# Retimed startup and steady-state schedule of the CIN tower: first field sums, x2 evacuation, second-tile gathers and first field copy

A Trainium2 kernel in raw Bass, reviewed for correctness before it was run.

## The reference

~~~python
import numpy as np
import jax
import jax.numpy as jnp
def _softmax(x, axis=-1):
    return jax.nn.softmax(x, axis=axis)
def _gelu(x):
    return jax.nn.gelu(x, approximate=True)
def _silu(x):
    return jax.nn.silu(x)
def _sigmoid(x):
    return jax.nn.sigmoid(x)
def _layernorm(x, axis=-1, eps=1e-05):
    m = jnp.mean(x, axis=axis, keepdims=True)
    v = jnp.var(x, axis=axis, keepdims=True)
    return (x - m) / jnp.sqrt(v + eps)
def _scatter_add(tgt, idx, src, axis=0):
    return tgt.at[idx].add(src)
def _segment_sum(src, seg, n):
    return jax.ops.segment_sum(src, seg, n)
kernel_name = 'mk_dlrm_tower_d1_rec_r8_18cb6b'
def setup_inputs(seed: int=0):
    np.random.seed(seed)
    _w = jnp.asarray
    def _rec_inputs():
        import jax
        import jax.numpy as jnp
        _tk = jax.random.key(seed)
        dense_ctx = jax.random.normal(jax.random.fold_in(_tk, 190), (2048, 16), jnp.float32)
        ids = jnp.stack([jax.random.randint(jax.random.fold_in(_tk, 200 + f), (2048,), 0, v, jnp.int32) for f, v in enumerate([125000, 12500, 1000, 1000, 12500, 1250, 125000, 12500, 1000, 1250, 1250, 1000, 1250, 1250, 1250, 125000, 1000, 125000, 1250, 12500, 12500, 1000, 1000, 12500, 125000, 12500, 1250, 1250, 1000, 125000, 1000, 12500])], axis=1)
        tbl_0 = 0.05 * jax.random.normal(jax.random.fold_in(_tk, 500 + 0), (125000, 16), jnp.float32)
        tbl_1 = 0.05 * jax.random.normal(jax.random.fold_in(_tk, 500 + 1), (12500, 16), jnp.float32)
        tbl_2 = 0.05 * jax.random.normal(jax.random.fold_in(_tk, 500 + 2), (1000, 16), jnp.float32)
        tbl_3 = 0.05 * jax.random.normal(jax.random.fold_in(_tk, 500 + 3), (1000, 16), jnp.float32)
        tbl_4 = 0.05 * jax.random.normal(jax.random.fold_in(_tk, 500 + 4), (12500, 16), jnp.float32)
        tbl_5 = 0.05 * jax.random.normal(jax.random.fold_in(_tk, 500 + 5), (1250, 16), jnp.float32)
        tbl_6 = 0.05 * jax.random.normal(jax.random.fold_in(_tk, 500 + 6), (125000, 16), jnp.float32)
        tbl_7 = 0.05 * jax.random.normal(jax.random.fold_in(_tk, 500 + 7), (12500, 16), jnp.float32)
        tbl_8 = 0.05 * jax.random.normal(jax.random.fold_in(_tk, 500 + 8), (1000, 16), jnp.float32)
        tbl_9 = 0.05 * jax.random.normal(jax.random.fold_in(_tk, 500 + 9), (1250, 16), jnp.float32)
        tbl_10 = 0.05 * jax.random.normal(jax.random.fold_in(_tk, 500 + 10), (1250, 16), jnp.float32)
        tbl_11 = 0.05 * jax.random.normal(jax.random.fold_in(_tk, 500 + 11), (1000, 16), jnp.float32)
        tbl_12 = 0.05 * jax.random.normal(jax.random.fold_in(_tk, 500 + 12), (1250, 16), jnp.float32)
        tbl_13 = 0.05 * jax.random.normal(jax.random.fold_in(_tk, 500 + 13), (1250, 16), jnp.float32)
        tbl_14 = 0.05 * jax.random.normal(jax.random.fold_in(_tk, 500 + 14), (1250, 16), jnp.float32)
        tbl_15 = 0.05 * jax.random.normal(jax.random.fold_in(_tk, 500 + 15), (125000, 16), jnp.float32)
        tbl_16 = 0.05 * jax.random.normal(jax.random.fold_in(_tk, 500 + 16), (1000, 16), jnp.float32)
        tbl_17 = 0.05 * jax.random.normal(jax.random.fold_in(_tk, 500 + 17), (125000, 16), jnp.float32)
        tbl_18 = 0.05 * jax.random.normal(jax.random.fold_in(_tk, 500 + 18), (1250, 16), jnp.float32)
        tbl_19 = 0.05 * jax.random.normal(jax.random.fold_in(_tk, 500 + 19), (12500, 16), jnp.float32)
        tbl_20 = 0.05 * jax.random.normal(jax.random.fold_in(_tk, 500 + 20), (12500, 16), jnp.float32)
        tbl_21 = 0.05 * jax.random.normal(jax.random.fold_in(_tk, 500 + 21), (1000, 16), jnp.float32)
        tbl_22 = 0.05 * jax.random.normal(jax.random.fold_in(_tk, 500 + 22), (1000, 16), jnp.float32)
        tbl_23 = 0.05 * jax.random.normal(jax.random.fold_in(_tk, 500 + 23), (12500, 16), jnp.float32)
        tbl_24 = 0.05 * jax.random.normal(jax.random.fold_in(_tk, 500 + 24), (125000, 16), jnp.float32)
        tbl_25 = 0.05 * jax.random.normal(jax.random.fold_in(_tk, 500 + 25), (12500, 16), jnp.float32)
        tbl_26 = 0.05 * jax.random.normal(jax.random.fold_in(_tk, 500 + 26), (1250, 16), jnp.float32)
        tbl_27 = 0.05 * jax.random.normal(jax.random.fold_in(_tk, 500 + 27), (1250, 16), jnp.float32)
        tbl_28 = 0.05 * jax.random.normal(jax.random.fold_in(_tk, 500 + 28), (1000, 16), jnp.float32)
        tbl_29 = 0.05 * jax.random.normal(jax.random.fold_in(_tk, 500 + 29), (125000, 16), jnp.float32)
        tbl_30 = 0.05 * jax.random.normal(jax.random.fold_in(_tk, 500 + 30), (1000, 16), jnp.float32)
        tbl_31 = 0.05 * jax.random.normal(jax.random.fold_in(_tk, 500 + 31), (12500, 16), jnp.float32)
        _rk = jax.random.fold_in(_tk, 7)
        W_top1 = 0.0693375 * jax.random.normal(jax.random.fold_in(_tk, 801), (208, 512), jnp.float32)
        W_top2 = 0.0441942 * jax.random.normal(jax.random.fold_in(_tk, 802), (512, 256), jnp.float32)
        W_top3 = 0.0625 * jax.random.normal(jax.random.fold_in(_tk, 803), (256, 1), jnp.float32)
        b_top1 = jnp.zeros((512,), jnp.float32)
        b_top2 = jnp.zeros((256,), jnp.float32)
        return (dense_ctx, ids, tbl_0, tbl_1, tbl_2, tbl_3, tbl_4, tbl_5, tbl_6, tbl_7, tbl_8, tbl_9, tbl_10, tbl_11, tbl_12, tbl_13, tbl_14, tbl_15, tbl_16, tbl_17, tbl_18, tbl_19, tbl_20, tbl_21, tbl_22, tbl_23, tbl_24, tbl_25, tbl_26, tbl_27, tbl_28, tbl_29, tbl_30, tbl_31, W_top1, b_top1, W_top2, b_top2, W_top3)
    dense_ctx, ids, tbl_0, tbl_1, tbl_2, tbl_3, tbl_4, tbl_5, tbl_6, tbl_7, tbl_8, tbl_9, tbl_10, tbl_11, tbl_12, tbl_13, tbl_14, tbl_15, tbl_16, tbl_17, tbl_18, tbl_19, tbl_20, tbl_21, tbl_22, tbl_23, tbl_24, tbl_25, tbl_26, tbl_27, tbl_28, tbl_29, tbl_30, tbl_31, W_top1, b_top1, W_top2, b_top2, W_top3 = _rec_inputs()
    def _L0_rec_setup():
        import jax, jax.numpy as jnp
        import numpy as np
        B, M, D = (2048, 32, 16)
        LAYERS = [64, 64, 64]
        key = jax.random.key(seed)
        ks = jax.random.split(key, 4)
        inp = {'embeddings': jax.random.normal(ks[0], (B, M, D), dtype=jnp.float32)}
        hk_1 = M
        for i, hk in enumerate(LAYERS):
            scale = (2.0 / (M * hk_1 + hk)) ** 0.5
            inp[f'W{i}'] = jax.random.normal(ks[i + 1], (M, hk_1, hk), dtype=jnp.float32) * scale
            hk_1 = hk
        return inp
    _L0_rec_all = _L0_rec_setup()
    _L0_rec_in = {k: v for k, v in _L0_rec_all.items() if k in ('W0', 'W1', 'W2')}
    del _L0_rec_all
    return {'dense_ctx': dense_ctx, 'ids': ids, 'tbl_0': tbl_0, 'tbl_1': tbl_1, 'tbl_2': tbl_2, 'tbl_3': tbl_3, 'tbl_4': tbl_4, 'tbl_5': tbl_5, 'tbl_6': tbl_6, 'tbl_7': tbl_7, 'tbl_8': tbl_8, 'tbl_9': tbl_9, 'tbl_10': tbl_10, 'tbl_11': tbl_11, 'tbl_12': tbl_12, 'tbl_13': tbl_13, 'tbl_14': tbl_14, 'tbl_15': tbl_15, 'tbl_16': tbl_16, 'tbl_17': tbl_17, 'tbl_18': tbl_18, 'tbl_19': tbl_19, 'tbl_20': tbl_20, 'tbl_21': tbl_21, 'tbl_22': tbl_22, 'tbl_23': tbl_23, 'tbl_24': tbl_24, 'tbl_25': tbl_25, 'tbl_26': tbl_26, 'tbl_27': tbl_27, 'tbl_28': tbl_28, 'tbl_29': tbl_29, 'tbl_30': tbl_30, 'tbl_31': tbl_31, 'W_top1': W_top1, 'b_top1': b_top1, 'W_top2': W_top2, 'b_top2': b_top2, 'W_top3': W_top3, 'L0_rec_W0': _L0_rec_in['W0'], 'L0_rec_W1': _L0_rec_in['W1'], 'L0_rec_W2': _L0_rec_in['W2']}
def reference(dense_ctx, ids, tbl_0, tbl_1, tbl_2, tbl_3, tbl_4, tbl_5, tbl_6, tbl_7, tbl_8, tbl_9, tbl_10, tbl_11, tbl_12, tbl_13, tbl_14, tbl_15, tbl_16, tbl_17, tbl_18, tbl_19, tbl_20, tbl_21, tbl_22, tbl_23, tbl_24, tbl_25, tbl_26, tbl_27, tbl_28, tbl_29, tbl_30, tbl_31, W_top1, b_top1, W_top2, b_top2, W_top3, L0_rec_W0, L0_rec_W1, L0_rec_W2):
    import jax
    import jax.numpy as jnp
    def _L0_rec_ref(embeddings, W0, W1, W2):
        import jax, jax.numpy as jnp
        import numpy as np
        B, M, D = (2048, 32, 16)
        LAYERS = [64, 64, 64]
        x0 = embeddings
        xk = x0
        outs = []
        for W in (W0, W1, W2):
            xk = jax.nn.relu(jnp.einsum('bmd,bhd,mhk->bkd', x0, xk, W))
            outs.append(jnp.sum(xk, axis=2))
        return jnp.concatenate(outs, axis=1)
    e = jnp.stack([tbl_0[ids[:, 0]], tbl_1[ids[:, 1]], tbl_2[ids[:, 2]], tbl_3[ids[:, 3]], tbl_4[ids[:, 4]], tbl_5[ids[:, 5]], tbl_6[ids[:, 6]], tbl_7[ids[:, 7]], tbl_8[ids[:, 8]], tbl_9[ids[:, 9]], tbl_10[ids[:, 10]], tbl_11[ids[:, 11]], tbl_12[ids[:, 12]], tbl_13[ids[:, 13]], tbl_14[ids[:, 14]], tbl_15[ids[:, 15]], tbl_16[ids[:, 16]], tbl_17[ids[:, 17]], tbl_18[ids[:, 18]], tbl_19[ids[:, 19]], tbl_20[ids[:, 20]], tbl_21[ids[:, 21]], tbl_22[ids[:, 22]], tbl_23[ids[:, 23]], tbl_24[ids[:, 24]], tbl_25[ids[:, 25]], tbl_26[ids[:, 26]], tbl_27[ids[:, 27]], tbl_28[ids[:, 28]], tbl_29[ids[:, 29]], tbl_30[ids[:, 30]], tbl_31[ids[:, 31]]], axis=1)
    z = _L0_rec_ref(e, L0_rec_W0, L0_rec_W1, L0_rec_W2)
    z = z.reshape(z.shape[0], -1)
    h = jnp.concatenate([z, dense_ctx], axis=1)
    h = jnp.maximum(h @ W_top1 + b_top1, 0.0)
    h = jnp.maximum(h @ W_top2 + b_top2, 0.0)
    y = h @ W_top3
    return y
_drawn_inputs = setup_inputs
def setup_inputs(seed=0):
    import zlib
    import numpy as np
    out = dict(_drawn_inputs(seed))
    spreads = {'b_top1': (0.0, 2.0), 'b_top2': (0.0, 0.8)}
    factors = {'tbl_0': 8.0,
     'tbl_1': 8.0,
     'tbl_2': 8.0,
     'tbl_3': 8.0,
     'tbl_4': 8.0,
     'tbl_5': 8.0,
     'tbl_6': 8.0,
     'tbl_7': 8.0,
     'tbl_8': 8.0,
     'tbl_9': 8.0,
     'tbl_10': 8.0,
     'tbl_11': 8.0,
     'tbl_12': 8.0,
     'tbl_13': 8.0,
     'tbl_14': 8.0,
     'tbl_15': 8.0,
     'tbl_16': 8.0,
     'tbl_17': 8.0,
     'tbl_18': 8.0,
     'tbl_19': 8.0,
     'tbl_20': 8.0,
     'tbl_21': 8.0,
     'tbl_22': 8.0,
     'tbl_23': 8.0,
     'tbl_24': 8.0,
     'tbl_25': 8.0,
     'tbl_26': 8.0,
     'tbl_27': 8.0,
     'tbl_28': 8.0,
     'tbl_29': 8.0,
     'tbl_30': 8.0,
     'tbl_31': 8.0,
     'L0_rec_W0': 3.395,
     'L0_rec_W1': 8.0,
     'L0_rec_W2': 8.0,
     'dense_ctx': 7.29}
    for name, (base, spread) in spreads.items():
        noise = np.random.default_rng([zlib.crc32(name.encode()), seed]).standard_normal(out[name].shape)
        drawn = base * np.exp(spread * noise) if base else spread * noise
        out[name] = jnp.asarray(drawn.astype(out[name].dtype))
    for name, factor in factors.items():
        out[name] = (out[name] * factor).astype(out[name].dtype)
    return out
~~~

## The kernel before

This version passed the check below.

~~~python
from contextlib import ExitStack
import concourse.bass as bass
import numpy as np
from concourse import mybir
FP32 = mybir.dt.float32
BF16 = mybir.dt.bfloat16
I32 = mybir.dt.int32
U32 = mybir.dt.uint32
ACT = mybir.ActivationFunctionType
ALU = mybir.AluOpType
AXIS = mybir.AxisListType
B, M, D, K = 2048, 32, 16, 64
NB = 128
BT = B // NB
BLK = 512
BLOCKS = B * D // BLK
PAIRS = BLOCKS // 2
H1, H2, ND = 512, 256, 16
ST = 5
GT = 4
UNITS = BLOCKS * GT
OFF = 6
LAST = UNITS + OFF
KEPT = 10
PARTS = [(1, 32, 96), (0, 0, 32), (0, 96, 128)]
BUFS = {1: 3, 2: 2}
MADE = GT
EARLY = 24
WARM = 16
TURN_AT = {1: (1, 3), 2: (2, 0), 4: (0, 0)}
SUMS_AT = {1: [(2, 1), (4, 0), (4, 3), (5, 1), (5, 3)], 2: [(2, 2), (3, 1), (4, 0), (4, 3), (5, 2)]}
L0_AT = {1: [(4, 1), (4, 3), (5, 1), (5, 3), (6, 1)], 2: [(3, 3), (4, 1), (4, 3), (5, 2), (6, 0)]}
X1_AT = {1: (6, 2), 2: (6, 2)}
for later in range(3, PAIRS):
    TURN_AT.setdefault(later, (-1, 1))
    SUMS_AT[later] = [(0, 2) if later == 4 else (0, 0), (1, 1), (2, 2), (4, 0), (4, 3)]
    L0_AT[later] = [(3, 0), (3, 2), (4, 2), (5, 0), (5, 2)]
    X1_AT[later] = (6, 0)
def places(table):
    at = {}
    for p, where in table.items():
        for t, (o, i) in enumerate(where if isinstance(where, list) else [where]):
            at[8 * (p - 1) + o, i] = (p, t)
    return at
TURNS, SUMS, L0S, X1S = (places(table) for table in (TURN_AT, SUMS_AT, L0_AT, X1_AT))
SPLIT_AT = {1: (8, 8), 2: (4, 5)}
for later in range(3, BT):
    SPLIT_AT[later] = (1, 4)
MID_TILE = {1: 2}
PIECES = 9
GROUPS = [(2 * g, 2) for g in range(7)] + [(14, 1), (15, 1)]
LAST_GROUP = len(GROUPS) - 1
WIDEST = 2 * NB
def pieces_at():
    at = {}
    for g, (first, tiles) in enumerate(GROUPS[:-1]):
        ready = 16 * (first + tiles - 1) + 31
        for q in range(PIECES):
            if g < LAST_GROUP - 2:
                at[ready + (4 * q if q < 8 else 30), 2] = (g, q)
            elif g == LAST_GROUP - 2:
                at[ready + q, 2] = (g, q)
            else:
                at[ready - 5 + q, 2] = (g, q)
    return at
PIECES_AT = pieces_at()
HALF = BLK // 2
X2S = {(4 * s + (OFF - 1 if s else OFF - 2), 0): s for s in range(BLOCKS)}
def halved(layer, s):
    return (layer, s) in ((1, 0), (2, BLOCKS - 1))
def tower(nc, dense_t, ids, tables, w_top1, b_top1, w_top2, b_top2, w_top3, w0_pairs, w0_all, w1, w2,
          sel_sums, identity, x0_rows, out):
    with ExitStack() as ctx:
        def sb(name, shape, dt=FP32):
            return ctx.enter_context(nc.sbuf_tensor(name, shape, dt))
        def pb(name, shape):
            return ctx.enter_context(nc.psum_tensor(name, shape, FP32))
        def sem(name):
            return ctx.enter_context(nc.semaphore(name))
        ident_b = sb("ident_b", [128, 128], BF16)
        sums = sb("sums", [128, ST, 128], BF16)
        u = sb("u", [128, ST + 1, K])
        wk = {1: sb("w1s", [128, 16, K]), 2: sb("w2s", [128, 16, K])}
        wt_a = sb("wt_a", [128, H1])
        wt_b = sb("wt_b", [K + ND + 1, H1])
        wt2 = sb("wt2", [128, H1 // 128, H2])
        wt3 = sb("wt3", [128, H2 // 128])
        bt2 = sb("bt2", [128, H2 // 128])
        idx = sb("idx", [128, BT, M], I32)
        emb = [sb(f"emb{i}", [128, M, D]) for i in range(2)]
        parts = sb("parts", [128, D, 4, M], BF16)
        rest = sb("rest", [128, D, M])
        x0 = [sb(f"x0_{i}", [128, 2, BLK], BF16) for i in range(2)]
        sq = [sb(f"sq{i}", [128, 2, BLK]) for i in range(2)]
        prod = {l: sb(f"prod{l}", [128, BUFS[l], GT, BLK]) for l in (1, 2)}
        kept = sb("kept", [128, KEPT, GT, BLK])
        zin = sb("zin", [128, 6, BLK])
        x3f = sb("x3f", [128, 4, BLK])
        x3 = x3f[0:K, :, :]
        fields = [x3f[96:128, 2 * i:2 * i + 2, :] for i in range(2)]
        z12 = sb("z12", [128, 2, WIDEST])
        z3d = sb("z3d", [K + ND + 1, 2, WIDEST])
        h1 = sb("h1", [128, H1 // 128, WIDEST])
        h2 = sb("h2", [128, H2 // 128, WIDEST])
        y = sb("y", [128, BT])
        y_last = sb("y_last", [1, NB])
        rows = MADE * GT
        flat = prod[1][:, :, :, :].rearrange("p a b n -> p (a b n)")
        pairs_in = flat[:, 0:2 * (ST + 1) * K].rearrange("p (a t k) -> p a t k", a=2, t=ST + 1)
        at = 2 * (ST + 1) * K
        all_in = flat[0:M, at:at + 2 * M * K].rearrange("p (m k) -> p m k", k=K)
        at += 2 * M * K
        wsum = flat[0:M, at:at + K]
        at += K
        ident = flat[:, at:at + 128]
        flat = prod[2][:, :, :, :].rearrange("p a b n -> p (a b n)")
        sums_raw = flat[:, 0:ST * 128].rearrange("p (t c) -> p t c", c=128)
        twice = flat[:, ST * 128:ST * 128 + (ST + 1) * K].rearrange("p (t k) -> p t k", k=K)
        pick = flat[:, 1024:1024 + rows * 64].bitcast(BF16).rearrange("p (b c) -> p b c", c=128)
        xp1 = pb("xp1", [128, BLK])
        accs = pb("accs", [128, 2, BLK])
        acc0 = pb("acc0", [128, BLK])
        wide = pb("wide", [128, 2, BLK])
        xe = pb("xe", [128, 2, BLK])
        xp = {1: xp1[:, :], 2: xe[:, 0, :]}
        exch = xe[:, 1, :]
        s_ids0 = sem("ids_first_loaded")
        s_ids = sem("ids_loaded")
        s_const = sem("consts_loaded")
        s_w0 = sem("w0_loaded")
        s_w12 = sem("w12_loaded")
        s_wtop = sem("wtop_loaded")
        s_early = sem("early_fields_gathered")
        s_gather = [sem(f"gathered{i}") for i in range(2)]
        s_sel = sem("selectors_ready")
        s_dense = [sem(f"dense_loaded{i}") for i in range(2)]
        s_wadd = sem("w0_added")
        s_u = sem("u_ready")
        s_pick = sem("row_selectors_ready")
        s_zero = sem("fourth_place_zero")
        s_high0 = sem("first_high_ready")
        s_rest0 = sem("first_rest_ready")
        s_mid0 = sem("first_middle_ready")
        s_low0 = sem("first_low_ready")
        s_turn0 = sem("first_turned")
        s_x0a = sem("first_block_turned_copied")
        s_x0b = sem("second_block_turned_copied")
        s_sum0 = sem("first_sums_ready")
        s_sq0 = sem("first_squares_ready")
        s_made = sem("row_made")
        s_madea = sem("row_kept_by_act")
        s_madeb = sem("row_kept_by_dve")
        s_high = sem("high_ready")
        s_rest = sem("rest_ready")
        s_mid = sem("middle_ready")
        s_low = sem("low_ready")
        s_wide = sem("wide_ready")
        s_took = sem("wide_taken")
        s_fields0 = sem("first_fields_copied")
        s_l0 = sem("l0_tile_done")
        s_fields = sem("fields_copied")
        s_stored = [sem(f"fields_stored{i}") for i in range(2)]
        s_kept = [sem(f"rows_kept{i}") for i in range(KEPT)]
        s_prod = {1: sem("prod1_ready"), 2: sem("prod2_ready")}
        s_done = {1: sem("unit1_done"), 2: sem("unit2_done")}
        s_x = {1: sem("x1_ready"), 2: sem("x2_ready")}
        s_xz = {1: sem("x1_taken"), 2: sem("x2_taken"), 3: sem("x3_taken")}
        s_zp = sem("z12_pair_added")
        s_zt = sem("z12_folding")
        s_z12 = sem("z12_ready")
        s_z3p = sem("z3_pair_added")
        s_z3t = sem("z3_folding")
        s_z3 = sem("z3_ready")
        s_z3l = sem("z3_last_folding")
        s_ev = sem("event_ready")
        s_taken = sem("event_taken")
        s_out = sem("out_stored")
        sum_banks = [wide, xe, accs, xe, accs]
        row_banks = [wide[:, 0, :], wide[:, 1, :], xe[:, 0, :], xe[:, 1, :], accs[:, 1, :]]
        by_dve = (1, 3)
        early, late = slice(0, EARLY), slice(EARLY, M)
        first_splits = [(slice(0, D), early), (slice(0, D // 2), late), (slice(D // 2, D), late)]
        def act_rows(b):
            return b - sum(r < b for r in by_dve)
        block = ctx.enter_context(nc.Block())
        @block.sync
        def _(sp):
            sp.dma_start(idx[:, 0, :], ids[0:NB, :]).then_inc(s_ids0, 16)
            sp.dma_start(ident, identity).then_inc(s_const, 16)
            sp.dma_start(sums_raw, sel_sums).then_inc(s_const, 16)
            sp.dma_start(idx[:, 1:BT, :], ids[NB:B, :].rearrange("(t p) f -> p t f", p=NB)).then_inc(s_ids, 16)
            for l, w in ((1, w1), (2, w2)):
                for lo, r in ((0, 0), (32, 1), (64, 1), (96, 0)):
                    sp.dma_start(wk[l][lo:lo + 32, :, :],
                                 w.rearrange("(r t) h k -> r h t k", r=2)[r, lo % 64:lo % 64 + 32])\
                        .then_inc(s_w12, 16)
            sp.dma_start(wt_a[:, :], w_top1[0:2 * K, :]).then_inc(s_wtop, 16)
            sp.dma_start(wt_b[0:K + ND, :], w_top1[2 * K:3 * K + ND, :]).then_inc(s_wtop, 16)
            sp.dma_start(wt_b[K + ND:K + ND + 1, :], b_top1.rearrange("(a n) -> a n", a=1)).then_inc(s_wtop, 16)
            sp.dma_start(wt2[:, :, :], w_top2.rearrange("(k p) n -> p k n", p=128)).then_inc(s_wtop, 16)
            sp.dma_start(wt3[:, :], w_top3.rearrange("(k p) n -> p (k n)", p=128),
                         allow_slow_non_contiguous=True).then_inc(s_wtop, 16)
            sp.dma_start(bt2[:, :], b_top2.rearrange("(k p) -> p k", p=128),
                         allow_slow_non_contiguous=True).then_inc(s_wtop, 16)
            def keep_rows(n):
                s, g = n // 4, n % 4
                if n >= KEPT:
                    sp.wait_ge(s_prod[2], n - KEPT + 1)
                for r, lo, hi in PARTS:
                    row = 16 * r + GT * g
                    sp.dma_start(
                        kept[lo:hi, n % KEPT, :, :].rearrange("p a n -> p (a n)"),
                        x0_rows[s // 2, s % 2:s % 2 + 1, row:row + GT, :].rearrange("j m n -> j (m n)")
                        .to_broadcast([hi - lo, GT * BLK])).then_inc(s_kept[n % KEPT], 16)
            def store_y(g):
                first, tiles = GROUPS[g]
                if g < LAST_GROUP:
                    sp.wait_ge(s_taken, 7 * g + 7)
                    sp.dma_start(out.rearrange("(t p) one -> p (t one)", p=NB)[:, first:first + tiles],
                                 y[:, first:first + tiles], allow_slow_non_contiguous=True).then_inc(s_out, 16)
                else:
                    sp.wait_ge(s_taken, 7 * g + 4)
                    sp.dma_start(out.rearrange("b one -> one b")[:, first * NB:B], y_last[:, :]).then_inc(s_out, 16)
            sp.wait_ge(s_fields0, 1)
            sp.dma_start(x0_rows[0].rearrange("j m n -> m j n"), fields[0]).then_inc(s_stored[0], 16)
            for n in range(MADE, UNITS):
                if n % 8 == 0 or n == MADE:
                    p = n // 8
                    sp.wait_ge(s_stored[p % 2], 16 * (p // 2 + 1))
                keep_rows(n)
            for g in range(len(GROUPS)):
                store_y(g)
            sp.wait_ge(s_out, 16 * len(GROUPS))
        @block.gpsimd
        def _(pool):
            def gather(t, lo, hi):
                if lo == 0 and t == 2:
                    pool.wait_ge(s_high0, len(first_splits))
                    pool.wait_ge(s_rest0, len(first_splits))
                elif lo == 0 and t > 2:
                    pool.wait_ge(s_high, t - 2)
                    pool.wait_ge(s_rest, t - 2)
                for m in range(lo, hi):
                    pool.indirect_dma_start(
                        emb[t % 2][:, m, :], None, tables[m],
                        bass.IndirectOffsetOnAxis(ap=idx[:, t, m:m + 1].bitcast(U32), axis=0)
                    ).then_inc(s_early if t == 0 and m < EARLY else s_gather[t % 2], 16)
            def split_rest(t):
                pool.wait_ge(s_high, t)
                pool.tensor_tensor(rest[:, :, :], emb[t % 2][:, :, :].rearrange("p m d -> p d m"),
                                   parts[:, :, 0, :], ALU.subtract).then_inc(s_rest, 1)
            def split_low(t):
                pool.wait_ge(s_mid, t)
                pool.tensor_tensor(parts[:, :, 2, :], rest[:, :, :], parts[:, :, 1, :],
                                   ALU.subtract).then_inc(s_low, 1)
            def z12_pair(pair):
                a = 2 * (pair % 3)
                pool.wait_ge(s_xz[1], 2 * pair + 2)
                pool.wait_ge(s_xz[2], 2 * pair + 2)
                pool.tensor_tensor(zin[:, a, :], zin[:, a, :], zin[:, a + 1, :], ALU.add).then_inc(s_zp, 1)
            def z12_fold(t):
                a, b = 2 * (2 * t % 3), 2 * ((2 * t + 1) % 3)
                pool.wait_ge(s_zp, 2 * t + 2)
                pool.tensor_tensor(zin[:, a, :], zin[:, a, :], zin[:, b, :], ALU.add).then_inc(s_zt, 1)
                pool.wait_ge(s_zt, 2 * t + 1)
                pool.tensor_tensor(zin[:, a, 0:2 * NB], zin[:, a, 0:2 * NB], zin[:, a, 2 * NB:4 * NB],
                                   ALU.add).then_inc(s_zt, 1)
                pool.wait_ge(s_zt, 2 * t + 2)
                g = [i for i, (first, tiles) in enumerate(GROUPS) if first <= t < first + tiles][0]
                c = (t - GROUPS[g][0]) * NB
                if g >= 2:
                    pool.wait_ge(s_ev, 7 * (g - 2) + 4)
                pool.tensor_tensor(z12[:, g % 2, c:c + NB], zin[:, a, 0:NB], zin[:, a, NB:2 * NB],
                                   ALU.add).then_inc(s_z12, 1)
            def z3_pair(pair):
                a = 2 * (pair % 2)
                pool.wait_ge(s_xz[3], 2 * pair + 2)
                pool.tensor_tensor(x3[:, a, :], x3[:, a, :], x3[:, a + 1, :], ALU.add).then_inc(s_z3p, 1)
            def z3_last_but_one():
                pool.wait_ge(s_z3p, PAIRS - 1)
                pool.wait_ge(s_xz[3], BLOCKS - 1)
                pool.tensor_tensor(x3[:, 0, :], x3[:, 0, :], x3[:, 2, :], ALU.add).then_inc(s_z3t, 1)
                pool.wait_ge(s_z3t, 2 * BT - 1)
                pool.tensor_tensor(x3[:, 0, 0:2 * NB], x3[:, 0, 0:2 * NB], x3[:, 0, 2 * NB:4 * NB],
                                   ALU.add).then_inc(s_z3t, 1)
                pool.wait_ge(s_z3t, 2 * BT)
                pool.tensor_tensor(x3[:, 0, 0:NB], x3[:, 0, 0:NB], x3[:, 0, NB:2 * NB], ALU.add).then_inc(s_z3t, 1)
            def z3_fold(t):
                pool.wait_ge(s_z3p, 2 * t + 2)
                pool.tensor_tensor(x3[:, 0, :], x3[:, 0, :], x3[:, 2, :], ALU.add).then_inc(s_z3t, 1)
                pool.wait_ge(s_z3t, 2 * t + 1)
                pool.tensor_tensor(x3[:, 0, 0:2 * NB], x3[:, 0, 0:2 * NB], x3[:, 0, 2 * NB:4 * NB],
                                   ALU.add).then_inc(s_z3t, 1)
                pool.wait_ge(s_z3t, 2 * t + 2)
                g = [i for i, (first, tiles) in enumerate(GROUPS) if first <= t < first + tiles][0]
                c = (t - GROUPS[g][0]) * NB
                if g >= 2:
                    pool.wait_ge(s_ev, 7 * (g - 2) + 4)
                pool.tensor_tensor(z3d[0:K, g % 2, c:c + NB], x3[:, 0, 0:NB], x3[:, 0, NB:2 * NB],
                                   ALU.add).then_inc(s_z3, 1)
            pool.wait_ge(s_ids0, 16)
            gather(0, 0, M)
            pool.wait_ge(s_ids, 16)
            for k, (ready, count) in enumerate(((s_turn0, 2), (s_x[1], 1), (s_prod[1], 4), (s_prod[1], 6))):
                pool.wait_ge(ready, count)
                gather(1, k * M // 4, (k + 1) * M // 4)
            split_rest(1)
            split_low(1)
            done = 0
            for n in range(10, LAST):
                t = n // 16 + 1
                if 2 <= t < BT and n % 16 == SPLIT_AT[t][0] + 1:
                    split_rest(t)
                if 2 <= t < BT and n % 16 == SPLIT_AT[t][1] + 1:
                    split_low(t)
                due = min(13 * (n - 9) // 4, M + 5 * (n - 19) // 2, M + 2 * (n - 5), M * (BT - 2))
                due = max(due, done)
                if due > done:
                    pool.wait_ge(s_prod[1], n)
                for k in range(done, due):
                    gather(2 + k // M, k % M, k % M + 1)
                done = due
                if n % 8 == 2:
                    z12_pair(n // 8 - 1)
                if n % 16 == 2 and n >= 18:
                    z12_fold(n // 16 - 1)
                if n % 8 == 7 and n >= 15 and n // 8 - 1 < PAIRS - 1:
                    z3_pair(n // 8 - 1)
                if n % 16 == 7 and n >= 23 and n // 16 - 1 < BT - 1:
                    z3_fold(n // 16 - 1)
            z3_last_but_one()
        @block.scalar
        def _(act):
            act.dma_start(pairs_in, w0_pairs).then_inc(s_w0, 16)
            act.dma_start(all_in, w0_all).then_inc(s_w0, 16)
            def load_dense(g):
                first, tiles = GROUPS[g]
                if g >= 2:
                    act.wait_ge(s_ev, 7 * (g - 2) + 4)
                act.dma_start(z3d[K:K + ND + 1, g % 2, 0:tiles * NB],
                              dense_t[:, first * NB:(first + tiles) * NB]).then_inc(s_dense[g % 2], 16)
            def split_first_high(k):
                d, m = first_splits[k]
                if k == 0:
                    act.wait_ge(s_early, 16 * EARLY)
                elif k == 1:
                    act.wait_ge(s_gather[0], 16 * (M - EARLY))
                nc.scalar.copy(parts[:, d, 0, m], emb[0][:, m, d].rearrange("p m d -> p d m")).then_inc(s_high0, 1)
            def split_first_mid(k):
                d, m = first_splits[k]
                act.wait_ge(s_rest0, k + 1)
                nc.scalar.copy(parts[:, d, 1, m], rest[:, d, m]).then_inc(s_mid0, 1)
            def first_square(t):
                if t >= 2:
                    act.wait_ge(s_l0, t - 1)
                act.wait_ge(s_sum0, t + 1)
                n = 2 if t < ST - 1 else 1
                nc.scalar.activation(sq[t % 2][:, 0:n, :], sum_banks[t][:, 0:n, :], ACT.Square).then_inc(s_sq0, 1)
            def keep_made(b):
                act.wait_ge(s_made, b + 1)
                nc.scalar.copy(kept[:, b // GT, b % GT, :], row_banks[b % len(row_banks)]).then_inc(s_madea, 1)
            def split_high(t):
                tile0 = M - EARLY if t % 2 == 0 else M
                act.wait_ge(s_gather[t % 2], 16 * (tile0 + M * (t // 2)))
                nc.scalar.copy(parts[:, :, 0, :], emb[t % 2][:, :, :].rearrange("p m d -> p d m"))\
                    .then_inc(s_high, 1)
            def split_mid(t):
                act.wait_ge(s_rest, t)
                nc.scalar.copy(parts[:, :, 1, :], rest[:, :, :]).then_inc(s_mid, 1)
            def take_x0(p):
                act.wait_ge(s_wide, 6 * (p - 1) + 1)
                nc.scalar.copy(x0[p % 2][:, :, :], wide[:, :, :]).then_inc(s_took, 1)
            def square(p, t):
                k = ST * p + t
                if k >= 2:
                    act.wait_ge(s_l0, k - 1)
                act.wait_ge(s_wide, 6 * (p - 1) + 2 + t)
                if t == 0:
                    if p >= 2:
                        act.wait_ge(s_stored[p % 2], 16 * (p // 2))
                    nc.scalar.copy(fields[p % 2], wide[0:M, :, :]).then_inc(s_fields, 1)
                n = 2 if t < ST - 1 else 1
                nc.scalar.activation(sq[k % 2][:, 0:n, :], wide[:, 0:n, :], ACT.Square).then_inc(s_took, 1)
                if t == 0:
                    act.wait_ge(s_fields, p)
                    act.dma_start(x0_rows[p].rearrange("j m n -> m j n"), fields[p % 2])\
                        .then_inc(s_stored[p % 2], 16)
            def take_x1(s):
                j = s % 2
                act.wait_ge(s_l0, ST * (s // 2 + 1))
                if s:
                    act.wait_ge(s_prod[1], 4 * s)
                src = acc0[64 * j:64 * j + 64, :]
                nc.scalar.activation(xp[1][0:64, :], src, ACT.Relu)
                nc.scalar.activation(xp[1][64:128, :], src, ACT.Relu).then_inc(s_x[1], 1)
                if s == 0:
                    for b in range(GT, rows):
                        keep_made(b)
                if s >= 6:
                    act.wait_ge(s_z12, (s - 6) // 4 + 1)
                nc.scalar.activation(zin[0:64, s % 6, :], src, ACT.Relu).then_inc(s_xz[1], 1)
            def take_x2(s):
                act.wait_ge(s_done[1], 4 * s + 4)
                if s:
                    act.wait_ge(s_prod[2], 4 * s)
                if halved(1, s):
                    src = [(accs[64 * c:64 * c + 64, s % 2, 0:HALF], slice(HALF * c, HALF * c + HALF))
                           for c in range(2)]
                else:
                    src = [(accs[0:64, s % 2, :], slice(0, BLK))]
                for half in range(2):
                    for bank, cols in src:
                        last = nc.scalar.activation(xp[2][64 * half:64 * half + 64, cols], bank, ACT.Relu)
                last.then_inc(s_x[2], 1)
                if s >= 6:
                    act.wait_ge(s_z12, (s - 6) // 4 + 1)
                for bank, cols in src:
                    last = nc.scalar.activation(zin[64:128, s % 6, cols], bank, ACT.Relu)
                last.then_inc(s_xz[2], 1)
            def take_x3(s):
                act.wait_ge(s_done[2], 4 * s + 4)
                if s >= 4:
                    act.wait_ge(s_z3, s // 4)
                if halved(2, s):
                    for c in range(2):
                        last = nc.scalar.activation(x3[:, s % 4, HALF * c:HALF * c + HALF],
                                                    accs[64 * c:64 * c + 64, s % 2, 0:HALF], ACT.Relu)
                else:
                    last = nc.scalar.activation(x3[:, s % 4, :], accs[64:128, s % 2, :], ACT.Relu)
                last.then_inc(s_xz[3], 1)
            def take_event(g, e):
                first, tiles = GROUPS[g]
                n = tiles * NB
                act.wait_ge(s_ev, 7 * g + e + 1)
                if e < 4:
                    nc.scalar.activation(h1[:, e, 0:n], exch[:, 0:n], ACT.Relu).then_inc(s_taken, 1)
                elif e < 6:
                    nc.scalar.activation(h2[:, e - 4, 0:n], exch[:, 0:n], ACT.Relu,
                                         bias=bt2[:, e - 4:e - 3]).then_inc(s_taken, 1)
                else:
                    nc.scalar.copy(y[:, first:first + tiles], exch[:, 0:tiles]).then_inc(s_taken, 1)
                if e == 3 and g + 2 < len(GROUPS):
                    load_dense(g + 2)
            def take_last(e):
                act.wait_ge(s_ev, 7 * LAST_GROUP + e + 1)
                if e == 0:
                    nc.scalar.activation(h1[:, :, 0:NB], exch[:, :].rearrange("p (c n) -> p c n", n=NB),
                                         ACT.Relu).then_inc(s_taken, 1)
                elif e < 3:
                    nc.scalar.activation(h2[:, e - 1, 0:NB], wide[:, e - 1, 0:NB], ACT.Relu,
                                         bias=bt2[:, e - 1:e]).then_inc(s_taken, 1)
                else:
                    nc.scalar.copy(y_last[:, :], exch[0:1, 0:NB]).then_inc(s_taken, 1)
            load_dense(0)
            load_dense(1)
            split_first_high(0)
            split_first_mid(0)
            split_first_high(1)
            split_first_high(2)
            split_first_mid(1)
            split_first_mid(2)
            act.wait_ge(s_turn0, 1)
            nc.scalar.copy(x0[0][:, 0, :], wide[:, 0, :]).then_inc(s_x0a, 1)
            for t in range(ST):
                first_square(t)
            for b in range(GT):
                if b not in by_dve:
                    keep_made(b)
            take_x1(0)
            act.wait_ge(s_wtop, 16 * 6)
            for n in range(LAST):
                for i in range(GT):
                    t = n // 16 + 1
                    if i == 1 and t < BT and n % 16 == SPLIT_AT[t][0]:
                        split_high(t)
                    if t < BT and n % 16 == SPLIT_AT[t][1] and i == MID_TILE.get(t, 1):
                        split_mid(t)
                    if (n, i) in X2S:
                        take_x2(X2S[n, i])
                    if n % 4 == (OFF + 4) % 4 and i == 0 and n >= OFF + 4:
                        take_x3((n - OFF - 4) // 4)
                    if (n, i) in TURNS:
                        take_x0(TURNS[n, i][0])
                    if (n, i) in SUMS:
                        square(*SUMS[n, i])
                    if n % 8 == 2 and i == 0 and n + 2 < UNITS:
                        take_x1((n + 2) // 4)
                    if (n, i) in X1S:
                        take_x1(2 * X1S[n, i][0])
                    if (n, i) in PIECES_AT:
                        g, q = PIECES_AT[n, i]
                        if q < 4 or q == 8:
                            take_event(g, min(q, 6))
                        elif q % 2:
                            take_event(g, 4 + (q - 4) // 2)
            take_x3(BLOCKS - 1)
            for e in range(4):
                take_last(e)
        @block.vector
        def _(dve):
            dve.wait_ge(s_const, 16 * 2)
            nc.vector.tensor_copy(sums[:, :, :], sums_raw).then_inc(s_sel, 1)
            nc.vector.tensor_copy(ident_b[:, :], ident).then_inc(s_sel, 1)
            dve.wait_ge(s_sel, 1)
            for c in range(2):
                field = sums[:, ST - 1, M + 16 * c:M + 16 * c + 2 * rows].rearrange("p (a b) -> p b a", a=2)
                nc.vector.tensor_copy(pick[:, :, 64 * c:64 * c + 64].rearrange("p b (a q) -> p b a q", a=2),
                                      field.unsqueeze(3).to_broadcast([128, rows, 2, 32])).then_inc(s_pick, 1)
            nc.vector.memset(parts[:, :, 3, :], 0.0).then_inc(s_zero, 1)
            dve.wait_ge(s_w0, 16 * 2)
            nc.vector.tensor_tensor(twice, pairs_in[:, 0, :, :], pairs_in[:, 1, :, :], ALU.add)\
                .then_inc(s_wadd, 1)
            nc.vector.tensor_reduce(wsum, all_in.rearrange("p m k -> p k m"), AXIS.X, ALU.add).then_inc(s_wadd, 1)
            dve.wait_ge(s_wadd, 2)
            nc.vector.tensor_scalar(u[:, :, :], twice, 0.5, None, ALU.mult).then_inc(s_wadd, 1)
            dve.wait_ge(s_wadd, 3)
            nc.vector.scalar_tensor_tensor(u[0:M, 0, :], wsum, -0.5, twice[0:M, 0, :], ALU.mult, ALU.add)\
                .then_inc(s_u, 1)
            def split_first_rest(k):
                d, m = first_splits[k]
                dve.wait_ge(s_high0, k + 1)
                nc.vector.tensor_tensor(rest[:, d, m], emb[0][:, m, d].rearrange("p m d -> p d m"),
                                        parts[:, d, 0, m], ALU.subtract).then_inc(s_rest0, 1)
            def split_first_low(k):
                d, m = first_splits[k]
                dve.wait_ge(s_mid0, k + 1)
                nc.vector.tensor_tensor(parts[:, d, 2, m], rest[:, d, m], parts[:, d, 1, m],
                                        ALU.subtract).then_inc(s_low0, 1)
            def keep_made(b):
                dve.wait_ge(s_made, b + 1)
                nc.vector.tensor_copy(kept[:, b // GT, b % GT, :], row_banks[b % len(row_banks)])\
                    .then_inc(s_madeb, 1)
            def z3_last():
                dve.wait_ge(s_xz[3], BLOCKS)
                nc.vector.tensor_tensor(x3[:, 3, 0:2 * NB], x3[:, 3, 0:2 * NB], x3[:, 3, 2 * NB:4 * NB],
                                        ALU.add).then_inc(s_z3l, 1)
                dve.wait_ge(s_z3l, 1)
                nc.vector.tensor_tensor(x3[:, 3, 0:NB], x3[:, 3, 0:NB], x3[:, 3, NB:2 * NB],
                                        ALU.add).then_inc(s_z3l, 1)
                dve.wait_ge(s_z3l, 2)
                dve.wait_ge(s_z3t, 2 * BT + 1)
                g = LAST_GROUP
                dve.wait_ge(s_ev, 7 * (g - 2) + 4)
                dve.wait_ge(s_z3, BT - 1)
                nc.vector.tensor_tensor(z3d[0:K, g % 2, 0:NB], x3[:, 3, 0:NB], x3[:, 0, 0:NB],
                                        ALU.add).then_inc(s_z3, 1)
            def products(layer, q):
                if q % 4 == 0:
                    dve.wait_ge(s_x[layer], q // 4 + 1)
                if layer == 1:
                    if q < MADE:
                        dve.wait_ge(s_madea, act_rows(GT * (q + 1)))
                        dve.wait_ge(s_madeb, len(by_dve))
                    else:
                        loads = q // KEPT + (q % KEPT >= MADE)
                        dve.wait_ge(s_kept[q % KEPT], 48 * loads)
                if q >= BUFS[layer]:
                    dve.wait_ge(s_done[layer], q - BUFS[layer] + 1)
                nc.vector.tensor_tensor(prod[layer][:, q % BUFS[layer], :, :], kept[:, q % KEPT, :, :],
                                        xp[layer][:, :].unsqueeze(1).to_broadcast([128, GT, BLK]),
                                        ALU.mult).then_inc(s_prod[layer], 1)
            split_first_rest(0)
            split_first_low(0)
            split_first_rest(1)
            split_first_rest(2)
            split_first_low(1)
            split_first_low(2)
            dve.wait_ge(s_turn0, 2)
            nc.vector.tensor_copy(x0[0][:, 1, :], wide[:, 1, :]).then_inc(s_x0b, 1)
            dve.wait_ge(s_sq0, 1)
            nc.vector.tensor_copy(fields[0], wide[0:M, :, :]).then_inc(s_fields0, 1)
            for b in by_dve:
                keep_made(b)
            for n in range(LAST):
                if n < UNITS:
                    products(1, n)
                if n >= OFF:
                    products(2, n - OFF)
            z3_last()
        @block.tensor
        def _(pe):
            mm = nc.tensor.matmul
            def turn_block(p, j):
                for i in range(4):
                    d = 8 * (p % 2) + 2 * i + j
                    last = mm(wide[:, j, i * NB:(i + 1) * NB], parts[:, d, :, :].rearrange("p a m -> p (a m)"),
                              ident_b[:, :], start=True, stop=True)
                return last
            def turn(p):
                if p == 1:
                    pe.wait_ge(s_low0, 3)
                    pe.wait_ge(s_madea, act_rows(rows))
                else:
                    pe.wait_ge(s_low, p // 2)
                    pe.wait_ge(s_took, 6 * (p - 1))
                turn_block(p, 0)
                turn_block(p, 1).then_inc(s_wide, 1)
            def sum_block(p, t, j, bank):
                for c in range(2):
                    last = mm(bank[64 * c:64 * c + 64, :], sums[:, t, 64 * c:64 * c + 64], x0[p % 2][:, j, :],
                              start=True, stop=True)
                return last
            def sum_last(p, bank):
                for j in range(2):
                    last = mm(bank[64 * j:64 * j + 64, :], sums[:, ST - 1, 0:64], x0[p % 2][:, j, :],
                              start=True, stop=True)
                return last
            def sum_fields(p, t):
                pe.wait_ge(s_took, 6 * (p - 1) + 1 + t)
                if t < ST - 1:
                    sum_block(p, t, 0, wide[:, 0, :])
                    last = sum_block(p, t, 1, wide[:, 1, :])
                else:
                    last = sum_last(p, wide[:, 0, :])
                last.then_inc(s_wide, 1)
            def l0_tile(p, t):
                k = ST * p + t
                if p == 0:
                    pe.wait_ge(s_sq0, t + 1)
                else:
                    pe.wait_ge(s_took, 6 * (p - 1) + 2 + t)
                if t == 0 and p:
                    pe.wait_ge(s_xz[1], 2 * p)
                for j in range(2):
                    w, squares = (u[:, t, :], sq[k % 2][:, j, :]) if t < ST - 1 else \
                        (u[:, t + j, :], sq[k % 2][:, 0, :])
                    last = mm(acc0[64 * j:64 * j + 64, :], w, squares, start=t == 0, stop=t == ST - 1)
                last.then_inc(s_l0, 1)
            def first_sums(t):
                if t == 0:
                    pe.wait_ge(s_x0a, 1)
                elif t >= 3:
                    pe.wait_ge(s_sq0, t - 1)
                if t < ST - 1:
                    sum_block(0, t, 0, sum_banks[t][:, 0, :])
                    if t == 0:
                        pe.wait_ge(s_x0b, 1)
                    last = sum_block(0, t, 1, sum_banks[t][:, 1, :])
                else:
                    last = sum_last(0, sum_banks[t][:, 0, :])
                last.then_inc(s_sum0, 1)
            def make_row(b):
                r = b - len(row_banks)
                if r >= 0 and r in by_dve:
                    pe.wait_ge(s_madeb, by_dve.index(r) + 1)
                elif r >= 0:
                    pe.wait_ge(s_madea, act_rows(r + 1))
                bank = row_banks[b % len(row_banks)]
                for c in range(2):
                    last = mm(bank[64 * c:64 * c + 64, :], pick[:, b, 64 * c:64 * c + 64], x0[0][:, 0, :],
                              start=True, stop=True)
                last.then_inc(s_made, 1)
            def contract(layer, q, i):
                t = GT * (q % 4) + i
                s = q // 4
                if i == 0:
                    pe.wait_ge(s_prod[layer], q + 1)
                if t == 0 and s >= 2:
                    pe.wait_ge(s_xz[layer + 1], s - 1)
                if t == 0 and (layer, s) in ((2, 0), (2, BLOCKS - 1)):
                    pe.wait_ge(s_xz[2], s + 1)
                if halved(layer, s):
                    for c in range(2):
                        last = mm(accs[64 * c:64 * c + 64, s % 2, 0:HALF], wk[layer][:, t, :],
                                  prod[layer][:, q % BUFS[layer], i, HALF * c:HALF * c + HALF],
                                  start=t == 0, stop=t == 15)
                else:
                    last = mm(accs[64 * (layer - 1):64 * layer, s % 2, :], wk[layer][:, t, :],
                              prod[layer][:, q % BUFS[layer], i, :], start=t == 0, stop=t == 15)
                if i == GT - 1:
                    last.then_inc(s_done[layer], 1)
            def h1_rows(g, q, at):
                n = GROUPS[g][1] * NB
                for src, w in ((z12[:, g % 2, 0:n], wt_a), (z3d[:, g % 2, 0:n], wt_b)):
                    for c in range(2):
                        col = 128 * q + 64 * c
                        last = mm(exch[64 * c:64 * c + 64, at:at + n], w[:, col:col + 64], src,
                                  start=w is wt_a, stop=w is wt_b)
                return last
            def h2_rows(g, j, bank, steps):
                n = GROUPS[g][1] * NB
                for k in steps:
                    for c in range(2):
                        col = 128 * j + 64 * c
                        last = mm(bank[64 * c:64 * c + 64, 0:n], wt2[:, k, col:col + 64], h1[:, k, 0:n],
                                  start=k == 0, stop=k == 3)
                return last
            def y_rows(g):
                for t in range(GROUPS[g][1]):
                    for k in range(2):
                        for c in range(2):
                            b = t * NB + 64 * c
                            last = mm(exch[64 * c:64 * c + 64, t:t + 1], h2[:, k, b:b + 64],
                                      wt3[:, k:k + 1], start=k == 0, stop=k == 1)
                return last
            def sums_ready(g):
                first, tiles = GROUPS[g]
                pe.wait_ge(s_dense[g % 2], 16 * (g // 2 + 1))
                pe.wait_ge(s_z12, first + tiles)
                pe.wait_ge(s_z3, first + tiles)
            def piece(g, q):
                if q < 4 or q % 2 == 0:
                    e = 7 * g + (q if q < 4 else q // 2 + 2)
                    if e:
                        pe.wait_ge(s_taken, e)
                if q == 0:
                    sums_ready(g)
                if q < 4:
                    h1_rows(g, q, 0).then_inc(s_ev, 1)
                elif q < 8:
                    last = h2_rows(g, (q - 4) // 2, exch, (0, 1) if q % 2 == 0 else (2, 3))
                    if q % 2:
                        last.then_inc(s_ev, 1)
                else:
                    y_rows(g).then_inc(s_ev, 1)
            pe.wait_ge(s_sel, 2)
            pe.wait_ge(s_pick, 2)
            pe.wait_ge(s_zero, 1)
            pe.wait_ge(s_u, 1)
            pe.wait_ge(s_early, 16 * EARLY)
            for k in range(WARM):
                if k == WARM - 2:
                    pe.wait_ge(s_low0, 2)
                    for j in range(2):
                        turn_block(0, j).then_inc(s_turn0, 1)
                mm(acc0[:, 0:(ST + 1) * K], u[:, 0:2, :].rearrange("p t k -> p (t k)"),
                   u[:, :, :].rearrange("p t k -> p (t k)"), start=True, stop=True)
            for t in range(3):
                first_sums(t)
            l0_tile(0, 0)
            first_sums(3)
            l0_tile(0, 1)
            first_sums(4)
            l0_tile(0, 2)
            pe.wait_ge(s_fields0, 1)
            pe.wait_ge(s_sq0, 4)
            for b in range(GT):
                make_row(b)
            l0_tile(0, 3)
            l0_tile(0, 4)
            for b in range(GT, 9):
                make_row(b)
            pe.wait_ge(s_w12, 16 * 8)
            pe.wait_ge(s_wtop, 16 * 6)
            for n in range(LAST):
                if n == 0:
                    for b in range(9, 12):
                        make_row(b)
                elif n == 1:
                    for b in range(12, rows):
                        make_row(b)
                for i in range(GT):
                    if n < UNITS:
                        contract(1, n, i)
                    if n >= OFF:
                        contract(2, n - OFF, i)
                    if (n, i) in TURNS:
                        turn(TURNS[n, i][0])
                    if (n, i) in SUMS:
                        sum_fields(*SUMS[n, i])
                    if (n, i) in L0S:
                        l0_tile(*L0S[n, i])
                    if (n, i) in PIECES_AT:
                        piece(*PIECES_AT[n, i])
            g = LAST_GROUP
            pe.wait_ge(s_taken, 7 * g)
            sums_ready(g)
            for q in range(4):
                last = h1_rows(g, q, q * NB)
            last.then_inc(s_ev, 1)
            pe.wait_ge(s_taken, 7 * g + 1)
            for j in range(2):
                h2_rows(g, j, wide[:, j, :], range(4)).then_inc(s_ev, 1)
            pe.wait_ge(s_taken, 7 * g + 3)
            for k in range(2):
                last = mm(exch[0:1, 0:NB], wt3[:, k:k + 1], h2[:, k, 0:NB], start=k == 0, stop=k == 1)
            last.then_inc(s_ev, 1)
def kernel(**inputs):
    import numpy as _np
    import concourse.bacc as _bacc
    from concourse import mybir as _mybir
    from concourse.bass_utils import run_bass_kernel_spmd as _run
    nc = _bacc.Bacc("TRN2", target_bir_lowering=False, num_devices=1)
    arrays = {}
    def dram(name, a):
        a = _np.ascontiguousarray(a)
        arrays[f"in_{name}"] = a
        return nc.dram_tensor(f"in_{name}", a.shape, _mybir.dt.from_np(a.dtype), kind="ExternalInput").ap()
    args = {n: dram(n, inputs[n]) for n in inputs if n not in ("dense_ctx", "L0_rec_W0")}
    p = _np.arange(128)[:, None, None]
    t = _np.arange(ST)[None, :, None]
    q = _np.arange(128)[None, None, :]
    shift = _np.where(4 * t + q // M <= M // 2, 4 * t + q // M, 0)
    sel_sums = (((p % M == q % M) | (p % M == (q % M + shift) % M)) & (p < 3 * M)).astype(_np.float32)
    w0 = _np.asarray(inputs["L0_rec_W0"])
    w0_pairs = _np.zeros((128, 2, ST + 1, K), _np.float32)
    for s in range(M // 2 + 1):
        for a in range(M):
            for row, tile in ((s % 4 * M + a, s // 4), (64 + a, ST))[:1 + (s // 4 == ST - 1)]:
                w0_pairs[row, 0, tile] = w0[a, (a + s) % M]
                if s < M // 2:
                    w0_pairs[row, 1, tile] = w0[(a + s) % M, a]
    w0_all = _np.concatenate([w0, w0.transpose(1, 0, 2)], axis=1)
    dense_t = _np.concatenate([_np.asarray(inputs["dense_ctx"]).T, _np.ones((1, B), _np.float32)])
    x0_rows = nc.dram_tensor("x0_rows", (PAIRS, 2, M, BLK), FP32, kind="Internal").ap()
    out = nc.dram_tensor("out_0", (B, 1), FP32, kind="ExternalOutput").ap()
    tower(nc, dram("dense_t", dense_t), args["ids"], [args[f"tbl_{f}"] for f in range(M)],
          args["W_top1"], args["b_top1"], args["W_top2"], args["b_top2"], args["W_top3"],
          dram("w0_pairs", w0_pairs), dram("w0_all", w0_all), args["L0_rec_W1"], args["L0_rec_W2"],
          dram("sel_sums", sel_sums),
          dram("identity", _np.eye(128, dtype=_np.float32)), x0_rows, out)
    r = _run(nc, [arrays], core_ids=[0])
    return r.results[0]["out_0"]
~~~

## The change

The edit shortens the pipeline's start and smooths its steady state without changing the arithmetic. The second pair's sums and layer-0 tiles move to earlier slots, and the x2 evacuation of even blocks moves one slot earlier. The second tile's embedding gathers are issued back to back instead of being paced by compute progress. The Vector engine copies the first block pair's field rows out of PSUM as soon as the first sums are ready, so that the DRAM round trip behind the kept rows starts sooner.

~~~diff
--- before.py
+++ after.py
@@ -27,10 +27,10 @@
 MADE = GT
 EARLY = 24
 WARM = 16
 TURN_AT = {1: (1, 3), 2: (2, 0), 4: (0, 0)}
-SUMS_AT = {1: [(2, 1), (4, 0), (4, 3), (5, 1), (5, 3)], 2: [(2, 2), (3, 1), (4, 0), (4, 3), (5, 2)]}
-L0_AT = {1: [(4, 1), (4, 3), (5, 1), (5, 3), (6, 1)], 2: [(3, 3), (4, 1), (4, 3), (5, 2), (6, 0)]}
+SUMS_AT = {1: [(2, 1), (3, 3), (4, 1), (4, 3), (5, 1)], 2: [(2, 2), (3, 1), (4, 0), (4, 3), (5, 2)]}
+L0_AT = {1: [(4, 0), (4, 2), (5, 0), (5, 2), (5, 3)], 2: [(3, 3), (4, 1), (4, 3), (5, 2), (6, 0)]}
 X1_AT = {1: (6, 2), 2: (6, 2)}
 for later in range(3, PAIRS):
     TURN_AT.setdefault(later, (-1, 1))
     SUMS_AT[later] = [(0, 2) if later == 4 else (0, 0), (1, 1), (2, 2), (4, 0), (4, 3)]
@@ -64,9 +64,14 @@
                 at[ready - 5 + q, 2] = (g, q)
     return at
 PIECES_AT = pieces_at()
 HALF = BLK // 2
-X2S = {(4 * s + (OFF - 1 if s else OFF - 2), 0): s for s in range(BLOCKS)}
+def x2_at():
+    at = {}
+    for s in range(BLOCKS):
+        at[(4, 0) if s == 0 else (4 * s + OFF - 2, 3) if s % 2 == 0 else (4 * s + OFF - 1, 0)] = s
+    return at
+X2S = x2_at()
 def halved(layer, s):
     return (layer, s) in ((1, 0), (2, BLOCKS - 1))
 def tower(nc, dense_t, ids, tables, w_top1, b_top1, w_top2, b_top2, w_top3, w0_pairs, w0_all, w1, w2,
           sel_sums, identity, x0_rows, out):
@@ -300,11 +305,9 @@
                                    ALU.add).then_inc(s_z3, 1)
             pool.wait_ge(s_ids0, 16)
             gather(0, 0, M)
             pool.wait_ge(s_ids, 16)
-            for k, (ready, count) in enumerate(((s_turn0, 2), (s_x[1], 1), (s_prod[1], 4), (s_prod[1], 6))):
-                pool.wait_ge(ready, count)
-                gather(1, k * M // 4, (k + 1) * M // 4)
+            gather(1, 0, M)
             split_rest(1)
             split_low(1)
             done = 0
             for n in range(10, LAST):
@@ -566,9 +569,9 @@
             split_first_low(1)
             split_first_low(2)
             dve.wait_ge(s_turn0, 2)
             nc.vector.tensor_copy(x0[0][:, 1, :], wide[:, 1, :]).then_inc(s_x0b, 1)
-            dve.wait_ge(s_sq0, 1)
+            dve.wait_ge(s_sum0, 1)
             nc.vector.tensor_copy(fields[0], wide[0:M, :, :]).then_inc(s_fields0, 1)
             for b in by_dve:
                 keep_made(b)
             for n in range(LAST):
~~~

## The check

The check is the build for the chip, then a run in the instruction-level simulator with its race detector on. The run must end, and the outputs must be finite and agree with the reference within bounds. The ways it can end:

A. it passes
B. a data race: two accesses to the same memory (SBUF, PSUM or DRAM) that nothing orders, a PSUM bank conflict among them
C. a semaphore race: a wait that different increments can meet, or an increment or clear that is not ordered with a wait and can change what the wait sees
D. deadlock or hang: instructions wait on each other for ever, whether the build finds the cycle, the simulator stops, or the run times out
E. NaN or inf turns up in an output or on the way
F. wrong values: finite, but they differ from the reference by more than the check allows
G. a read of memory that was never written or still holds another tile's data, or an access out of bounds
H. the build refuses the kernel: no space, an operand or instruction that the hardware rules do not allow, or a check of the builder such as low-precision accumulation
I. the chip stops the program with an error

## The review, before the run

**Pair 1 sums and layer-0 slots.** PE emits sums at (2,1), (3,3), (4,1), (4,3), (5,1) and `l0_tile` at (4,0), (4,2), (5,0), (5,2), (5,3).
- `square(1,t)` waits `s_l0 >= 4+t`. For t=2 this is 6, met by `l0_tile(1,0)` at (4,0), before the sum at (4,1). For t=3 it is 7, met at (4,2). For t=4 it is 8, met at (5,0).
- `l0_tile(1,t)` waits `s_took >= 2+t`, raised by a square that precedes it in every case.
- Reuse of `acc0` is held by `pe.wait_ge(s_xz[1], 2*p)`. `take_x1(1)` sits at ACT (2,0), ahead of PE (4,0).
- `take_x1(2)` at (6,2) needs `s_l0 >= 10`, reached at (5,3). There is no cycle and the counts match.

**x2 move.** For even s > 0, `take_x2(s)` goes from (4s+5,0) to (4s+4,3), which puts it ahead of the square in that same slot.
- It waits `s_done[1] >= 4s+4`, met by PE at n=4s+3.
- It waits `s_prod[2] >= 4s`, met by DVE at n=4s+5. DVE gets there with `take_x1(s+1)`, issued by ACT at n=4s+2, and with PE finished through n=4s+3.
- Neither depends on the square it now precedes. That square's consumers are later: `l0_tile(p,4)` at (5,2) for pairs 3 and up, and `l0_tile(2,3)` at (5,2) for pair 2.
- The `s_z12` wait is met by a Pool step about ten units earlier.
- Overwriting `xp[2]` is still held by `s_prod[2]`, and `accs` reuse by `s_xz`. The last slots, 252 and 257, lie below LAST=262.

**Unpaced `gather(1, 0, M)`.** `emb[1]` has no earlier user, and its index columns are covered by `pool.wait_ge(s_ids, 16)`.
- `split_high(1)` waits for the full 16*32 on `s_gather[1]`. Tile 3's gathers reuse that semaphore only after `s_high` and `s_rest` reach 1.
- The removed waits also ordered Pool after early compute, so `rest` and `parts` need checking. `split_rest(1)` waits `s_high >= 1`. ACT raises it after `take_x0(1)`, which follows PE `turn(1)`, which waited `s_low0 >= 3`. DVE's and ACT's tile-0 uses are therefore still ordered first.
- Reuse of `emb[0]` by `gather(2)` keeps its `s_high0` and `s_rest0` waits.

**First field copy: the least trusted place.** DVE now runs `dve.wait_ge(s_sum0, 1)` and then `nc.vector.tensor_copy(fields[0], wide[0:M, :, :])`.
- ACT's `first_square(0)` also waits `s_sum0 >= 1`, then reads `sum_banks[0][:, 0:2, :]`, which is `wide`. One PE increment releases both engines.
- DVE covers partitions 0–31 of both banks. ACT covers partitions 0–127 of the same two banks, so quadrant 0 of each bank is read by two engines with nothing between them.
- The old `s_sq0 >= 1` was the only edge ordering this pair.
- The data is safe: PE rewrites `wide` in `make_row(0)` only after `s_fields0 >= 1` and `s_sq0 >= 4`. In the ordinary sense this is only read against read.
- The Trainium skill's page on PSUM counts two engines on one bank and quadrant as a collision even when both only read, with wrong data likely on the chip.
- Elsewhere the kernel keeps ACT and DVE apart. The x0 copies take `wide[:, 0, :]` and `wide[:, 1, :]` separately, and `keep_made` splits the row banks of the first four rows by engine. The `accs` halves sit in different quadrants. The earlier version's pass therefore gives no evidence that such an overlap is tolerated.

**Other checks.** Shapes, dtypes, initialisation and arithmetic are unchanged. `fields[0]` has no earlier user, and its next writer waits `s_stored[0]`.

The remaining uncertainty is whether the detector treats two reads of one bank as a conflict.

Chances: A 0.33, B 0.57, C 0.02, D 0.03, E 0.01, F 0.01, G 0.01, H 0.01, I 0.01.

Forecast: B

## The result

The version failed with a data race.

~~~text
PsumBankConflict: PSUM bank conflict (core 0): Activation READ(wide) and the earlier DVE READ(wide) both use PSUM bank 4, partitions 0-31, and nothing orders them: the earlier instruction is DVE instruction #17 and engine Activation is only synchronized with DVE instructions through #16. Two engines may not access one 2048-byte PSUM bank within the same 32-partition quadrant at the same time, reads included and whether or not their bytes overlap (here partitions 0-31 on DVE and 0-127 on Activation): the bank is one single-ported RAM per partition and the hardware does not arbitrate. On trn2 the NEFF runs to completion and NRT reports TRAINIUM_NC_ERROR_TYPE_PSUM_COLLISION (NRT_EXEC_COMPLETED_WITH_ERR, code 1004), a colliding read can return corrupted data and a colliding Activation or DVE write is mostly dropped; measured for every pairing of a PE write, an Activation read or write and a DVE read or write in one block, clean across quadrants and across banks. Order the two with a semaphore wait, or put them on different banks. (neuron-cc's scheduler fences such pairs, in a pass concourse does not run; Tile serializes the accesses to each PSUM bank.)
Prior Instruction I-5213 : DVE TensorCopy wait:S[first_sums_ready]>=1 out=[dt.float32@x3f_set+196608:[[2048, 32], [1, 1024]]] in=[dt.float32@wide_set:[[1024, 32], [1, 1024]]]  update:S[first_fields_copied]++1
Current Instruction I-3351 : ACT Activation wait:S[first_sums_ready]>=1 out=[dt.float32@sq0_set:[[1024, 128], [1, 1024]]] in=[dt.float32@wide_set:[[1024, 128], [1, 1024]], 0, 1, 0] func=ActivationFunctionType.Square  update:S[first_squares_ready]++1
~~~

## The repair

A later version passed the same check. Against the failing version:

~~~diff
--- before.py
+++ after.py
@@ -570,7 +570,7 @@
             split_first_low(2)
             dve.wait_ge(s_turn0, 2)
             nc.vector.tensor_copy(x0[0][:, 1, :], wide[:, 1, :]).then_inc(s_x0b, 1)
-            dve.wait_ge(s_sum0, 1)
+            dve.wait_ge(s_sq0, 1)
             nc.vector.tensor_copy(fields[0], wide[0:M, :, :]).then_inc(s_fields0, 1)
             for b in by_dve:
                 keep_made(b)
~~~

## Why

**The fault.** The cause is one changed wait in the Vector engine's startup code:

`dve.wait_ge(s_sum0, 1)`
`nc.vector.tensor_copy(fields[0], wide[0:M, :, :]).then_inc(s_fields0, 1)`

ACT's `first_square(0)` runs `act.wait_ge(s_sum0, t + 1)` with t=0, so it waits for the same value. It then squares `sum_banks[t][:, 0:n, :]`. For t=0 that is `wide`, with n=2, so both banks. One PE increment from `first_sums(0)` therefore releases both engines onto the same PSUM.

DVE reads partitions 0–31 of both banks, since M is 32. ACT reads partitions 0–127 of both. Quadrant 0 of each bank is shared.

**The numbers in the message.** The DVE instructions in code order are:
- two selector copies, two `pick` copies and the memset: #1 to #5;
- the four W0 instructions: #6 to #9;
- the six calls of `split_first_rest` and `split_first_low`: #10 to #15;
- the copy into `x0[0][:, 1, :]`: #16;
- the copy into `fields[0]`: #17.

PE waits `s_x0b` inside `first_sums(0)` before it raises `s_sum0`. ACT's wait on `s_sum0` therefore orders it after DVE #16 and after nothing later. The tool says exactly this: "only synchronized with DVE instructions through #16".

In allocation order `xp1` takes one bank, `accs` two, `acc0` one, and `wide` comes next. Bank 4 is thus `wide[:, 0, :]` if banks are handed out from 0 in that order. Both instructions read bank 5 as well, though the message names only bank 4.

**The order in the other direction.** DVE's wait on `s_sum0` says nothing about ACT's square either. Before the change, `s_sq0 >= 1` made DVE wait until the square had completed, and no other line ordered the pair.

**The repair.** It restores `dve.wait_ge(s_sq0, 1)`. The square itself raises `s_sq0` through its `.then_inc(s_sq0, 1)`, so DVE starts its read after ACT's read has finished. That is a true order and not only a silenced check.

No other early reader of `wide` remains open. ACT's remaining first squares use `xe` and `accs`. PE rewrites `wide` in `make_row(0)` only after `pe.wait_ge(s_fields0, 1)` and `pe.wait_ge(s_sq0, 4)`.

**What has nothing to do with it.** The passing version keeps the new `SUMS_AT` and `L0_AT` entries for pair 1, the new `x2_at` table and the unpaced `gather(1, 0, M)`. The repair changes one line and the check then passes, so these three changes are acquitted under this check.

**What is not settled.** Nothing shown gives the time that the earlier copy would have saved. Splitting the overlap bank by bank, as the x0 copies do, could keep some of it (not run). The message also does not say whether the two reads overlapped in simulated time; it reports only that nothing orders them.

## On a chip

Yes, if the two reads overlap in time. The Trainium skill's PSUM page reports measurements on trn2 in which a ScalarE read and a VectorE read of one bank and quadrant raised the collision error on every execute, with colliding readers mostly getting wrong data. The tool message names the same collision error and says that a colliding read can return corrupted data. Whether these two instructions would overlap on a chip is not run, although one semaphore value releases both.

## The review in hindsight

The review was right and named the exact pair. The deciding step was "One PE increment releases both engines", followed by the partition ranges and the finding that the old `s_sq0 >= 1` was the only edge between the two. It then took the bank-and-quadrant rule from the PSUM page and did not stop at "read against read".

It left 0.33 on a pass because it was unsure whether the detector counts two reads as a conflict. The run shows that it does.

There is one small flaw. In arguing that the kernel elsewhere keeps ACT and DVE apart, it cites "The `accs` halves sit in different quadrants." DVE never reads `accs`: `by_dve = (1, 3)` selects `wide[:, 1, :]` and `xe[:, 1, :]` from `row_banks`. That example concerns PE writes against ACT reads. The x0 copies and the row-bank split carry the argument without it.

## What to carry to other kernels

When a wait on a consumer's semaphore is replaced by a wait on the producer's, list every other engine that the same producer increment releases, and compare their PSUM banks and 32-partition quadrants. In PSUM, two reads of one bank and quadrant by different engines need an order just as a read and a write do, even where the data cannot change. A wait that looks like needless serialisation between two readers may be the only thing keeping them off one bank.
